# A change to a kernel

A Trainium2 kernel in raw Bass. Each change is traced through the code before it is run; then its result is given, and at the end why.

## The inputs

From the reference program:

~~~python
kernel_name = 'mk_gnn_ffn_d1_gnn_r32_b0f516'
~~~

The reference program's inputs, by name, type and shape:

~~~text
x: float32 [3125, 256]
src: int32 [53125]
dst: int32 [53125]
L0_gnn_Wq: float32 [256, 256]
L0_gnn_bq: float32 [256]
L0_gnn_Wk: float32 [256, 256]
L0_gnn_bk: float32 [256]
L0_gnn_Wv: float32 [256, 256]
L0_gnn_bv: float32 [256]
L0_gnn_Wskip: float32 [256, 256]
L0_gnn_bskip: float32 [256]
L0_gnn_ln1_g: float32 [256]
L0_gnn_ln1_b: float32 [256]
L0_gnn_W1: float32 [256, 1024]
L0_gnn_b1: float32 [1024]
L0_gnn_W2: float32 [1024, 256]
L0_gnn_b2: float32 [256]
L0_gnn_ln2_g: float32 [256]
L0_gnn_ln2_b: float32 [256]
L0_ffn_Wr: float32 [256, 8]
L0_ffn_br: float32 [8]
L0_ffn_W1: float32 [8, 256, 256]
L0_ffn_b1: float32 [8, 256]
L0_ffn_g1: float32 [8, 256]
L0_ffn_be1: float32 [8, 256]
L0_ffn_m1: float32 [8, 256]
L0_ffn_v1: float32 [8, 256]
L0_ffn_W2: float32 [8, 256, 256]
L0_ffn_b2: float32 [8, 256]
L0_ffn_g2: float32 [8, 256]
L0_ffn_be2: float32 [8, 256]
L0_ffn_m2: float32 [8, 256]
L0_ffn_v2: float32 [8, 256]
L0_ffn_Wo: float32 [8, 256, 256]
L0_ffn_bo: float32 [8, 256]
~~~

## The kernel

This version passes the check below. Parts that the changes do not touch are left out, as marked.

~~~python
from contextlib import ExitStack
import concourse.bass as bass
# ... lines 3 to 8 stand in the diff
AX = mybir.AxisListType
P = 128
N, HID, E = 3125, 256, 53125
H, D = 4, 64
FF = 4 * HID
NB, BP = 25, 125
KC = HID // P
LT = 2
TL = LT * P
TILES = (E + TL - 1) // TL
TG, TP = 2, TILES // 2
STEPS = TILES + NB - 1
CP = 8
C = STEPS // CP
SG, SP_ = 2, STEPS // 2
W = LT * CP
CR = 4
RING = CR * CP
R = H * W
HW_ = D + 1
HALFW = H * HW_
KVW = 2 * HALFW
NEG = -1.0e30
FAR = 8192.0
PV_LAG = CP + 6
SUM_LAG = CP + 8
ADD_LAG = SUM_LAG + 1
NQ, NA, NO = 4, 2, 4
GU = 5
G = NB // GU
GN = GU * BP
# ... lines 40 to 45 stand in the diff
def held(eng, turn):
    eng.sem_inc(turn, 1)
def project(nc, ctx, io, keep):
    c = ExitStack()
    with c:
        def sb(name, shape, dt=F32):
            return c.enter_context(nc.sbuf_tensor(name, shape, dt))
        def pb(name, shape):
            return c.enter_context(nc.psum_tensor(name, shape, F32))
        def sem(name):
            return ctx.enter_context(nc.semaphore(name))
        xs = sb("xs", [BP, NB, HID])
# ... lines 58 to 63 left out
        ve = sb("ve", [BP, NB])
        mh = sb("mh", [BP, NB])
        rs = sb("rs", [BP, NB])
# ... lines 67 to 81 left out
        before = sb("before", [TP, TG, NB])
# ... lines 83 to 86 left out
        first = sb("first", [NB, 1])
# ... lines 88 to 97 left out
        v1 = sb("v1", [P, LT * STEPS])
        v2 = sb("v2", [P, LT * STEPS])
# ... lines 100 to 102 left out
        psT = [pb(f"psT{b}", [P, 512]) for b in range(2)]
# ... lines 104 to 111 left out
        s_st, s_mv, s_ve, s_rs = sem("s_st"), sem("s_mv"), sem("s_ve"), sem("s_rs")
        s_xn, s_tr, s_xt, s_pr = sem("s_xn"), sem("s_tr"), sem("s_xt"), sem("s_pr")
        s_q, s_rest, s_row, s_pad = sem("s_q"), sem("s_rest"), sem("s_row"), sem("s_pad")
        s_qh, s_r1, s_qm, s_ql = sem("s_qh"), sem("s_r1"), sem("s_qm"), sem("s_ql")
        ident, iotaF, iotaP, one = keep["ident"], keep["iotaF"], keep["iotaP"], keep["one"]
        ones = keep["ones"]
        q3 = keep["q3"]
# ... lines 119 to 148 left out
            def store(t, b):
                sp.wait_ge(s_row, t + 1)
                sp.dma_start(kv_v[:, t, :], kvst[:, b, :]).then_inc(s_kvo[b], 16)
                sp.dma_start(res_v[:, t, :], resst[:, b, :]).then_inc(s_reso[b], 16)
# ... lines 153 to 185 left out
            def split(t, b, first_use):
                pool.wait_ge(s_qh, t + 1)
                nc.gpsimd.tensor_tensor(r32[:, b, :], q32[:, b, :], q3[:, 0, bass.ds(t, 1), :].rearrange("p a d -> p (a d)"),
                                        ALU.subtract).then_inc(s_r1, 1)
                pool.wait_ge(s_qm, t + 1)
                nc.gpsimd.tensor_tensor(q3[:, 2, bass.ds(t, 1), :].rearrange("p a d -> p (a d)"), r32[:, b, :],
                                        q3[:, 1, bass.ds(t, 1), :].rearrange("p a d -> p (a d)"),
                                        ALU.subtract).then_inc(s_ql, 1)
# ... lines 194 to 302 left out
            nc.vector.tensor_scalar(keep["brow"][:, :], psX[0][0:1, 0:STEPS], -1.0, None, ALU.add).then_inc(s_tab, 1)
# ... lines 304 to 371 left out
            nc.vector.tensor_copy(by_step(keep["srcI"][:, :]), as_made(psW[0][0], P))
            nc.vector.tensor_copy(by_step(keep["dstR"][:, :]), as_made(psW[0][1], P))
# ... lines 374 to 379 left out
            nc.vector.tensor_tensor(keep["valN"][:, :], v1[:, :], v2[:, :], ALU.add)
# ... lines 381 to 384 left out
                    nc.vector.tensor_copy(keep["fwd"][:, :, h, 1 + l:W + 1:LT],
                                          psT[0][0:1, l * STEPS:(l + 1) * STEPS].rearrange("p (c j) -> p c j", c=C))
                nc.vector.tensor_tensor(keep["bwd"][:, :, h, 1:W + 1], pasts[:, :, ::-1], nxt[:, :, ::-1], ALU.add)
                nc.vector.tensor_copy(keep["nxt"][:, :, h, :], nxt)
# ... lines 389 to 393 left out
def attend(nc, ctx, io, keep):
    c = ExitStack()
    with c:
        def sb(name, shape, dt=F32):
            return c.enter_context(nc.sbuf_tensor(name, shape, dt))
        def pb(name, shape):
            return c.enter_context(nc.psum_tensor(name, shape, F32))
        def sem(name):
            return ctx.enter_context(nc.semaphore(name))
        ident, iotaF, iotaP, one = keep["ident"], keep["iotaF"], keep["iotaP"], keep["one"]
        q3, acc, brow = keep["q3"], keep["acc"], keep["brow"]
        dstR, valN = keep["dstR"], keep["valN"]
# ... lines 406 to 425 left out
        carry = sb("carry", [1, H, W + 1])
        back = sb("back", [1, H, W + 1])
        iv = sb("iv", [1, H, W])
        inh = sb("inh", [1, H, W])
# ... lines 430 to 433 left out
        psQ = [pb(f"psQ{b}", [P, 512]) for b in range(NQ)]
        psA = [pb(f"psA{b}", [P, 512]) for b in range(NA)]
        psM = pb("psM", [P, 512])
        psR = pb("psR", [P, 512])
# ... lines 438 to 444 stand in the diff
        s_mv, s_mp = sem("s_maxv"), sem("s_maxp")
        s_nrow, s_exp, s_fx, s_resc = sem("s_nrow"), sem("s_exp"), sem("s_fx"), sem("s_rescaled")
        s_pv, s_oh, s_agg, s_acc = sem("s_pv"), sem("s_oh"), sem("s_agg"), sem("s_acc")
        drel_row = io["drel"].rearrange("s l -> (s l)")
        block = c.enter_context(nc.Block())
        ROUNDS = STEPS // RING
        def walk(eng, at):
            for j in range(RING):
                at(0, j, True)
            with eng.Fori(1, ROUNDS) as i:
                for j in range(RING):
                    at(i, j, False)
            for place in range(RING * ROUNDS, STEPS + ADD_LAG):
                at(place // RING, place % RING, False)
        def live(i, j, fresh, lag=0):
# ... lines 460 to 482 left out
        def _(pool):
            def at(i, j, fresh):
# ... lines 485 to 487 left out
                cc, par = CR * i + j // CP, j // CP % 2
                if j % CP == 0:
# ... lines 490 to 494 left out
                    nc.gpsimd.tensor_copy(idx[:, par, :], keep["srcI"][:, bass.ds(W * cc, W)]).then_inc(s_idx, 1)
                    nc.gpsimd.tensor_copy(stc[:, par, :, :], keep["startN"][:, bass.ds(W * cc, W)].unsqueeze(1)
                                          .broadcast_to([P, H, W])).then_inc(s_idx, 1)
                    pool.wait_ge(s_idx, 2 * cc + 2)
                    held(pool, s_turn[1])
                if not (fresh and j < CP):
                    pool.wait_ge(s_prod, step - CP + 1)
                    held(pool, s_turn[1])
                if not (fresh and j < RING - CP):
                    pool.wait_ge(s_agg, step - (RING - CP) + 1)
                    held(pool, s_turn[1])
                for k in range(LT):
                    nc.gpsimd.indirect_dma_start(
# ... lines 508 to 514 stand in the diff
            def at(i, j, fresh):
                m = CR * i + j // CP - 1
                jj = j % CP
                if staged(i, j, fresh):
                    if jj == 0:
                        act.wait_ge(s_mp, NT * m + T_IN)
                        nc.scalar.activation(nrow[:, 0:P], psM[0:R, P:2 * P], ACT.Copy).then_inc(s_nrow, 1)
                    if jj == 6:
                        act.wait_ge(s_mv, NV * m + V_FMIN)
                        nc.scalar.activation(fx[:, :], fm[:, :], ACT.Exp, scale=SCALE).then_inc(s_fx, 1)
                        act.wait_ge(s_mv, NV * m + V_DIFF)
                        out = ring[:, :, (j // CP - 1) % CR, :].rearrange("p w (h e) -> p h w e", h=H)[:, :, :, D]
                        nc.scalar.activation(out, dif[:, :, :], ACT.Exp, scale=SCALE).then_inc(s_exp, 1)
                if live(i, j, fresh, PV_LAG):
# ... lines 529 to 531 left out
                    for k in range(LT):
                        for h in range(H):
                            row = ring[:, LT * (sj % CP) + k, sj // CP, h * HW_:(h + 1) * HW_]
                            last = nc.scalar.activation(row[:, 0:D], row[:, 0:D], ACT.Copy, scale=row[:, D:HW_])
# ... lines 536 to 538 left out
        def _(pe):
            pe.wait_ge(s_set, 5)
            def expand(i, j, fresh):
                step, cc, par, jj = RING * i + j, CR * i + j // CP, j // CP % 2, j % CP
# ... lines 543 to 609 left out
        def _(dve):
# ... lines 611 to 622 left out
            def maximum(i, j, part):
# ... lines 624 to 687 left out
                if at == (6, 0):
                    dve.wait_ge(s_mp, mp + T_OUT)
                    nc.vector.tensor_tensor(dif[:, :, :], alm[:, :, :], psM[:, 256:256 + R].rearrange("p (h w) -> p h w", h=H),
                                            ALU.subtract).then_inc(s_mv, 1)
                if at == (7, 0):
                    dve.wait_ge(s_mp, mp + T_FAC)
                    at_noh = (j // CP - 1) % CR
                    nc.vector.tensor_scalar(fac[:, :], psM[0:BP, 400:400 + H], noh[:, at_noh:at_noh + 1], None,
                                            ALU.add).then_inc(s_mv, 1)
            def at(i, j, fresh):
                step = RING * i + j
                cc, q, jj = CR * i + j // CP, j // CP, j % CP
                now = staged(i, j, fresh)
                if live(i, j, fresh, ADD_LAG):
# ... lines 702 to 708 stand in the diff
                    nc.vector.tensor_tensor(prod[:, j % 2, :].rearrange("p (k d) -> p k d", k=LT),
                                            psQ[j % NQ][:, :].rearrange("p (k d) -> p k d", k=LT),
                                            ring[:, LT * jj:LT * jj + LT, q + 1, 0:HID], ALU.mult).then_inc(s_prod, 1)
                if now:
                    maximum(i, j, 0)
                if live(i, j, fresh, SUM_LAG - 1):
                    bo = step - SUM_LAG + 1
                    sj = (j - SUM_LAG + 1) % RING
                    if not (fresh and j < SUM_LAG - 1 + NO):
                        dve.wait_ge(s_agg, bo - NO + 1)
                    nc.vector.tensor_tensor(oh[:, sj % NO, :, :], iotaF[:, 0:BP].unsqueeze(1).broadcast_to([P, LT, BP]),
                                            dstR[:, bass.ds(LT * bo, LT)].unsqueeze(2).broadcast_to([P, LT, BP]),
# ... lines 721 to 725 left out
                if live(i, j, fresh, ADD_LAG):
# ... lines 727 to 732 left out
                    row = acc[:, bass.ds(blk, 1), :].rearrange("p a d -> p (a d)")
# ... lines 734 to 741 left out
                if (j - ADD_LAG + 1) % CP == 0 and live(i, j, fresh, ADD_LAG - 1):
# ... lines 743 to 748 left out
                    row = acc[:, bass.ds(blk, 1), :].rearrange("p a (h e) -> p (a h) e", h=H)
                    nc.vector.tensor_tensor(row, row, fac[:, :].unsqueeze(2).broadcast_to([BP, H, HW_]), ALU.mult).then_inc(s_resc, 1)
            walk(dve, at)
def mlp(nc, ctx, io, keep):
    c = ExitStack()
    with c:
        def sb(name, shape, dt=F32):
            return c.enter_context(nc.sbuf_tensor(name, shape, dt))
        def pb(name, shape):
# ... lines 758 to 765 stand in the diff
        b1c = sb("b1c", [P, FC])
        g1b = sb("g1b", [BP, HID])
        be1 = sb("be1", [BP, HID])
        b2b = sb("b2b", [BP, HID])
        g2b = sb("g2b", [BP, HID])
        be2 = sb("be2", [BP, HID])
# ... lines 772 to 778 left out
        hT = sb("hT", [P, KC, GN])
        gT = sb("gT", [P, FC, GN])
        st = sb("st1", [BP, GU, 6])
        mv = sb("mv1", [BP, GU, 2])
        ve = sb("ve1", [BP, 3, GU])
# ... lines 784 to 789 stand in the diff
        psF = [pb(f"psF{b}", [P, 512]) for b in range(3)]
        psO = [pb(f"psO{b}", [P, 512]) for b in range(2)]
        psB = pb("psB", [P, 512])
        s_w1, s_w2, s_row, s_half = sem("m_w1"), sem("m_w2"), sem("m_row"), sem("m_half")
        s_res, s_xin = sem("m_res"), sem("m_xin")
        s_den, s_resu, s_xinu = sem("m_den"), sem("m_resu"), sem("m_xinu")
        s_ln1, s_mv1, s_rs1, s_h, s_hb = sem("m_ln1"), sem("m_mv1"), sem("m_rs1"), sem("m_h"), sem("m_hb")
        s_ve1, s_ve2 = sem("m_ve1"), sem("m_ve2")
# ... lines 798 to 807 stand in the diff
            def group(g, fresh):
                if not fresh:
                    sp.wait_ge(s_resu, g)
                sp.dma_start(res[:, :, :], res_v[:, bass.ds(g, 1), :, :].rearrange("p g u d -> p (g u) d")).then_inc(s_res, 16)
                if not fresh:
# ... lines 813 to 843 stand in the diff
                for u in range(GU):
                    act.wait_ge(s_tr, GU * g + u + 1)
                    nc.scalar.activation(hT[:, :, u * BP:(u + 1) * BP],
                                         psT[u % 2][:, 0:KC * BP].rearrange("p (k n) -> p k n", k=KC), ACT.Copy).then_inc(s_hT, 1)
            def gelu(g, fresh):
                if not fresh:
                    act.wait_ge(s_fo, GU * g)
                for n, (m, (a, b)) in enumerate((m, ab) for m in range(FC) for ab in HALVES):
                    act.wait_ge(s_ff, 2 * FC * g + n + 1)
                    nc.scalar.activation(gT[:, m, a:b], psF[n % 3][:, 0:b - a], ACT.Gelu, bias=b1c[:, m:m + 1]).then_inc(s_ge, 1)
            columns(0)
# ... lines 855 to 860 left out
        def _(pe):
            def columns(g, fresh):
                pe.wait_ge(s_h, g + 1)
                for u in range(GU):
                    if not (fresh and u < 2):
                        pe.wait_ge(s_hT, GU * g + max(u - 1, 0))
                    for k in range(KC):
                        last = nc.tensor.transpose(psT[u % 2][:, k * BP:(k + 1) * BP], h[:, u, k * P:(k + 1) * P],
                                                   ident[0:BP, 0:BP])
                    last.then_inc(s_tr, 1)
            def first(g, fresh):
                pe.wait_ge(s_hT, GU * g + GU)
                for n, (m, (a, b)) in enumerate((m, ab) for m in range(FC) for ab in HALVES):
                    if not (fresh and n < 3):
                        pe.wait_ge(s_ge, 2 * FC * g + n - 2)
                    for k in range(KC):
                        last = nc.tensor.matmul(psF[n % 3][:, 0:b - a], w1[:, k, m * P:(m + 1) * P], hT[:, k, a:b],
                                                start=(k == 0), stop=(k == KC - 1))
                    last.then_inc(s_ff, 1)
            def second(g, fresh):
                pe.wait_ge(s_ge, 2 * FC * g + 2 * FC)
                for u in range(GU):
                    if not (fresh and u < 2):
                        pe.wait_ge(s_y, GU * g + max(u - 1, 0))
                    for m in range(FC):
                        last = nc.tensor.matmul(psO[u % 2][0:BP, 0:HID], gT[:, m, u * BP:(u + 1) * BP], w2[:, m, :],
                                                start=(m == 0), stop=(m == FC - 1))
                    last.then_inc(s_fo, 1)
            pe.wait_ge(s_row, 96)
            nc.tensor.transpose(psB[:, 0:FC], b1r[:, :], ident[0:FC, 0:FC]).then_inc(s_bt, 1)
            columns(0, True)
# ... lines 892 to 897 stand in the diff
                first(g, False)
                columns(g + 1, False)
                second(g, False)
            first(G - 1, False)
            second(G - 1, False)
        @block.vector
        def _(dve):
            wide = acc[:, :, :].rearrange("p t (h e) -> p t h e", h=H)
            nc.vector.tensor_scalar(den[:, :, :], wide[:, :, :, D], 1e-16, None, ALU.add).then_inc(s_den, 1)
# ... lines 907 to 945 left out
            def norm2(g):
# ... lines 947 to 959 left out
                for u in range(GU):
                    last = nc.vector.tensor_scalar(z[:, u, :], z[:, u, :], mv2[:, u, 0:1], rs[:, 1, u:u + 1],
# ... lines 962 to 969 left out
                nc.vector.tensor_tensor(x1[:, bass.ds(GU * g, GU), :], z[:, :, :], xin[:, :, :], ALU.add).then_inc(s_xinu, 1)
                dve.wait_ge(s_xinu, g + 1)
                held(dve, s_turn[1])
                for u in range(GU):
                    nc.vector.bn_stats(st2[:, u, :], x1[:, bass.ds(GU * g + u, 1), :].rearrange("p t d -> p (t d)")).then_inc(s_st3, 1)
                dve.wait_ge(s_st3, GU * g + GU)
                held(dve, s_turn[1])
                for u in range(GU):
                    nc.vector.bn_aggr(mvs[:, u, :], st2[:, u, :]).then_inc(s_mvs, 1)
# ... lines 979 to 984 stand in the diff
            norm2(G - 1)
def experts(nc, ctx, io, keep):
    c = ExitStack()
    with c:
        def sb(name, shape, dt=F32):
            return c.enter_context(nc.sbuf_tensor(name, shape, dt))
        def pb(name, shape):
# ... lines 992 to 1073 stand in the diff
                    if q == NJ - 2 and not last_group:
# ... lines 1075 to 1089 stand in the diff
                pe.wait_ge(s_xg, g + 1)
                for u in range(GU):
                    if u < 2 and not (isinstance(g, int) and g == 0):
                        pe.wait_ge(s_wT, 2 * g)
                    if u >= 2:
                        pe.wait_ge(s_xT, GU * g + u - 1)
                    for k in range(KC):
# ... lines 1097 to 1108 stand in the diff
                for b, us in ((0, (0, 1, 2)), (1, (3, 4))):
                    for n, u in enumerate(us):
                        last = nc.tensor.transpose(psT[b][0:NE, n * BP:(n + 1) * BP], wt[:, u, :], ident[0:BP, 0:BP])
                    last.then_inc(s_wtp, 1)
            def biases(g):
                pe.wait_ge(s_wT, 2 * g + 2)
                for u in range(GU):
                    if u < 2:
                        if not (isinstance(g, int) and g == 0):
                            pe.wait_ge(s_cb, IT * g)
                    else:
                        pe.wait_ge(s_cb, IT * g + u - 1)
                    nc.tensor.matmul(psO[u % 2][0:BP, 0:HID], wT[:, u * BP:(u + 1) * BP], bo[:, :], start=True, stop=True
# ... lines 1122 to 1149 stand in the diff
                        biases(g)
                    if (layer, e) == (1, NE - 1) and not last_group:
                        columns(g + 1)
                third(g, NE - 1)
                if not last_group:
# ... lines 1155 to 1179 stand in the diff
            def softmax(g):
                dve.wait_ge(s_lg, g + 1)
                nc.vector.tensor_tensor(lg[:, :, :], psT[0][0:BP, 256:256 + GU * NE].rearrange("p (u e) -> p u e", u=GU),
                                        br[:, :].unsqueeze(1).broadcast_to([BP, GU, NE]), ALU.add).then_inc(s_sx, 1)
# ... lines 1184 to 1186 left out
                nc.vector.tensor_tensor(lg[:, :, :], lg[:, :, :], mx[:, :].unsqueeze(2).broadcast_to([BP, GU, NE]),
                                        ALU.subtract).then_inc(s_sx, 1)
                dve.wait_ge(s_ex, g + 1)
                nc.vector.tensor_reduce(sm[:, :], ex[:, :, :], AX.X, ALU.add).then_inc(s_sm, 1)
# ... lines 1191 to 1193 left out
                nc.vector.tensor_tensor(wt[:, :, :], ex[:, :, :], mx[:, :].unsqueeze(2).broadcast_to([BP, GU, NE]),
                                        ALU.mult).then_inc(s_wt, 1)
                dve.wait_ge(s_wtp, 2 * g + 1)
                nc.vector.tensor_copy(wT[:, 0:3 * BP], psT[0][0:NE, 0:3 * BP]).then_inc(s_wT, 1)
                dve.wait_ge(s_wtp, 2 * g + 2)
                nc.vector.tensor_copy(wT[:, 3 * BP:GN], psT[1][0:NE, 0:2 * BP]).then_inc(s_wT, 1)
# ... lines 1200 to 1243 stand in the diff
    with ExitStack() as ctx:
        keep = {}
        def sb(stack, name, shape, dt=F32):
            keep[name] = stack.enter_context(nc.sbuf_tensor("k_" + name, shape, dt))
        sb(ctx, "ident", [P, P])
        sb(ctx, "iotaF", [P, P])
# ... lines 1250 to 1273 stand in the diff
def kernel(**inputs):
    import numpy as _np
    import concourse.bacc as _bacc
    from concourse import mybir as _mybir
    from concourse.bass_utils import run_bass_kernel_spmd as _run
    nc = _bacc.Bacc("TRN2", target_bir_lowering=False, num_devices=1)
    arrays, io = {}, {}
    for name in _INS:
        a = _np.ascontiguousarray(inputs[name])
        arrays[f"in_{name}"] = a
        io[name] = nc.dram_tensor(f"in_{name}", a.shape, _mybir.dt.from_np(a.dtype), kind="ExternalInput").ap()
    io["out"] = nc.dram_tensor("out_0", (N, HID), _mybir.dt.float32, kind="ExternalOutput").ap()
# ... lines 1286 to 1288 left out
~~~

## The check

Each version is built for the chip and then run in the instruction-level simulator with its race detector on. The run must end, and the outputs must be finite and agree with the reference within bounds. A version can fail by a data race, a semaphore race, a deadlock, NaN or inf, wrong values, a read of memory that it has not written, or a refusal by the build. The simulator fills memory that was never written with NaN and refuses most reads of bytes that still belong to an earlier tile. The race detector takes semaphore waits and drains, with what follows from them, as order. Queue order serves between TensorE's matmuls and transposes, except in the row-tile case below; on another engine it does not order a compute instruction's write after an earlier compute instruction's read, whatever the distance. It also counts as data races, when nothing orders them, two engines on one PSUM bank and 32-partition quadrant, reads included; two matmuls from different row tiles of one tiling mode into one bank and quadrant; and two Pool instructions in which different Q7 cores both read or both write the same 16 partitions, the cores being counted from each operand's start partition. A wait on an engine's compute instruction covers its earlier compute instructions. Most reads of SBUF or PSUM bytes last written under another tensor's name are refused, padding included.

## Change 1, to the kernel above

~~~diff
--- before.py
+++ after.py
@@ -3,6 +3,7 @@
 from concourse import mybir
 F32 = mybir.dt.float32
 BF16 = mybir.dt.bfloat16
+F32R = mybir.dt.float32r
 I32 = mybir.dt.int32
 ALU = mybir.AluOpType
 ACT = mybir.ActivationFunctionType
@@ -40,6 +41,9 @@
 HALF = 313
 HALVES = [(0, HALF), (HALF, GN)]
 NE = 8
+GNP = GN + 1
+HALVES_P = [(0, 314), (314, GNP)]
+NP = 2 * NE
 LN_EPS = 1e-5
 BN_EPS = 1e-3
 SCALE = float(D) ** -0.5
@@ -438,7 +442,7 @@
         s_set = sem("s_set")
         s_turn = [sem("s_turn_sp"), sem("s_turn_pool"), sem("s_turn_pe")]
         s_idx = sem("s_idx")
-        s_kv = [sem(f"s_kv{k}") for k in range(RING)]
+        s_kv = [sem(f"s_kv{k}") for k in range(CP)]
         s_bc = [sem(f"s_bc{b}") for b in range(2)]
         s_oht, s_noh = sem("s_oht"), sem("s_noh")
         s_qe, s_prod, s_alpha = sem("s_qe"), sem("s_prod"), sem("s_alpha")
@@ -508,7 +512,7 @@
                         out=ring[:, LT * (j % CP) + k, j // CP:j // CP + 2, :].rearrange("p t e -> p (t e)"),
                         out_offset=None, in_=io["kv"],
                         in_offset=bass.IndirectOffsetOnAxis(ap=idx[:, par, LT * (j % CP) + k:LT * (j % CP) + k + 1], axis=0)
-                    ).then_inc(s_kv[j], 16)
+                    ).then_inc(s_kv[j % CP], 16)
             walk(pool, at)
         @block.scalar
         def _(act):
@@ -702,7 +706,7 @@
                     b = step - ADD_LAG
                     blk = nc.vector.value_load(brow[0:1, bass.ds(b, 1)], min_val=0, max_val=NB - 1)
                 if live(i, j, fresh):
-                    dve.wait_ge(s_kv[j], 32 * i + 32)
+                    dve.wait_ge(s_kv[jj], 16 * LT * (cc + 1))
                     dve.wait_ge(s_qe, step + 1)
                     if not (fresh and j < 2):
                         dve.wait_ge(s_alpha, step - 1)
@@ -758,8 +762,9 @@
             return c.enter_context(nc.psum_tensor(name, shape, F32))
         def sem(name):
             return ctx.enter_context(nc.semaphore(name))
-        ident, acc, x1, mv3 = keep["ident"], keep["acc"], keep["x1"], keep["mv3"]
+        ident, acc, mv3 = keep["ident"], keep["acc"], keep["mv3"]
         FC = FF // P
+        x1 = sb("x1", [BP, NB, HID])
         w1 = sb("w1", [P, KC, FF])
         w2 = sb("w2", [P, FC, HID])
         b1r = sb("b1r", [FC, P])
@@ -784,6 +789,12 @@
         rs = sb("rs1", [BP, 3, GU])
         mh = sb("mh1", [BP, GU])
         st2 = sb("st2", [BP, GU, 6])
+        prm = sb("prm", [NP, 8, P])
+        vf = sb("vf", [P, 2, 16])
+        mhv = sb("mhv", [P, 2, 16])
+        hv = sb("hv", [NP, 2, P])
+        tmp = sb("tmp", [NP, 2, P])
+        sc = sb("sc", [NP, 4, P])
         mv2 = sb("mv2", [BP, GU, 2])
         mvs = sb("mvs", [BP, GU, 2])
         psT = [pb(f"psT2{b}", [P, 512]) for b in range(2)]
@@ -798,10 +809,13 @@
         s_tr, s_hT, s_ff, s_ge, s_fo = sem("m_tr"), sem("m_hT"), sem("m_ff"), sem("m_ge"), sem("m_fo")
         s_y, s_ln2, s_mv2, s_rs2, s_x1, s_mv3 = sem("m_y"), sem("m_ln2"), sem("m_mv2"), sem("m_rs2"), sem("m_x1"), sem("m_mv3")
         s_turn = [sem("m_turn_pool"), sem("m_turn_dve")]
-        s_mvs = sem("m_mvs")
-        s_bt, s_bc, s_st3, s_we = sem("m_bt"), sem("m_bc"), sem("m_st3"), sem("m_we")
+        s_mvs, s_ve3, s_rs3 = sem("m_mvs"), sem("m_ve3"), sem("m_rs3")
+        s_prm, s_vf, s_vs, s_hv, s_hvd, s_hvl = sem("m_prm"), sem("m_vf"), sem("m_vs"), sem("m_hv"), sem("m_hvd"), sem("m_hvl")
+        s_sc, s_tm, s_scp, s_scT = sem("m_sc"), sem("m_tm"), sem("m_scp"), sem("m_scT")
+        s_bt, s_bc, s_st3, s_x1o = sem("m_bt"), sem("m_bc"), sem("m_st3"), sem("m_x1o")
         res_v = io["res"].rearrange("(g u p) d -> p g u d", p=BP, u=GU)
         x_v = io["x"].rearrange("(g u p) d -> p g u d", p=BP, u=GU)
+        x1_v = io["x1"].rearrange("(g u p) d -> p g u d", p=BP, u=GU)
         block = c.enter_context(nc.Block())
         @block.sync
         def _(sp):
@@ -813,31 +827,52 @@
                     sp.wait_ge(s_xinu, g)
                 sp.dma_start(xin[:, :, :], x_v[:, bass.ds(g, 1), :, :].rearrange("p g u d -> p (g u) d")).then_inc(s_xin, 16)
             group(0, True)
+            for k, a in enumerate(("v1", "v2")):
+                sp.dma_start(vf[:, k, :], io["L0_ffn_" + a].rearrange("e (a b) -> (e a) b", b=16)).then_inc(s_vf, 16)
             for t, a in ((g1b, "ln1_g"), (be1, "ln1_b"), (b2b, "b2"), (g2b, "ln2_g"), (be2, "ln2_b")):
                 sp.dma_start(t[:, :], io["L0_gnn_" + a].partition_broadcast(BP)).then_inc(s_row, 16)
             sp.dma_start(b1r[:, :], io["L0_gnn_b1"].rearrange("(c p) -> c p", p=P)).then_inc(s_row, 16)
             sp.dma_start(w1[:, :, :], io["L0_gnn_W1"].rearrange("(k p) n -> p k n", p=P)).then_inc(s_w1, 16)
             sp.dma_start(w2[:, :, :], io["L0_gnn_W2"].rearrange("(k p) n -> p k n", p=P)).then_inc(s_w2, 16)
+            for k, a in enumerate(("b1", "g1", "be1", "m1", "b2", "g2", "be2", "m2")):
+                sp.dma_start(prm[:, k, :], io["L0_ffn_" + a].rearrange("e (m p) -> (e m) p", p=P)).then_inc(s_prm, 16)
+            sp.wait_ge(s_hv, 1)
+            sp.dma_start(io["roots"].rearrange("l (q b) -> q l b", b=16), vf[:, :, :]).then_inc(s_hvd, 16)
+            sp.wait_ge(s_hvd, 16)
+            sp.dma_start(hv[:, :, :], io["roots"].rearrange("l (r p) -> r l p", p=P)).then_inc(s_hvl, 16)
+            def store(g):
+                sp.wait_ge(s_xinu, g + 1)
+                sp.dma_start(x1_v[:, bass.ds(g, 1), :, :].rearrange("p g u d -> p (g u) d"),
+                             x1[:, bass.ds(GU * g, GU), :]).then_inc(s_x1o, 16)
             with sp.Fori(1, G) as g:
                 group(g, False)
-            for l, n in enumerate(("W1", "W2", "Wo")):
-                sp.dma_start(keep["we"][l][:, :, :, :], io["L0_ffn_" + n].rearrange("e (k p) n -> p e k n", p=P)).then_inc(s_we, 16)
-            sp.wait_ge(s_we, 48)
+                store(g - 1)
+            store(G - 1)
+            sp.wait_ge(s_x1o, 16 * G)
         @block.gpsimd
         def _(pool):
             nc.gpsimd.memset(mh[:, :], -0.5).then_inc(s_half, 1)
-            pool.wait_ge(s_half, 1)
-            def root(g, k, m, s_m, s_v, s_r):
+            nc.gpsimd.memset(mhv[:, :, :], -0.5).then_inc(s_half, 1)
+            pool.wait_ge(s_half, 2)
+            pool.wait_ge(s_vf, 32)
+            nc.gpsimd.tensor_scalar(vf[:, :, :], vf[:, :, :], BN_EPS, None, ALU.add).then_inc(s_vs, 1)
+            pool.wait_ge(s_vs, 1)
+            nc.gpsimd.tensor_tensor(vf[:, :, :], vf[:, :, :], mhv[:, :, :], ALU.pow).then_inc(s_hv, 1)
+            def root(g, k, m, s_m, s_v, s_r, out=None):
                 pool.wait_ge(s_m, GU * g + GU)
                 held(pool, s_turn[0])
                 nc.gpsimd.tensor_scalar(ve[:, k, :], m[:, :, 1], LN_EPS, None, ALU.add).then_inc(s_v, 1)
                 pool.wait_ge(s_v, g + 1)
-                nc.gpsimd.tensor_tensor(rs[:, k, :], ve[:, k, :], mh[:, :], ALU.pow).then_inc(s_r, 1)
+                nc.gpsimd.tensor_tensor(rs[:, k, :] if out is None else out, ve[:, k, :], mh[:, :], ALU.pow).then_inc(s_r, 1)
+            def root3(g):
+                root(g, 2, mvs, s_mvs, s_ve3, s_rs3, keep["rs3"][:, bass.ds(GU * g, GU)])
             root(0, 0, mv, s_mv1, s_ve1, s_rs1)
             with pool.Fori(0, G - 1) as g:
                 root(g + 1, 0, mv, s_mv1, s_ve1, s_rs1)
                 root(g, 1, mv2, s_mv2, s_ve2, s_rs2)
+                root3(g)
             root(G - 1, 1, mv2, s_mv2, s_ve2, s_rs2)
+            root3(G - 1)
         @block.scalar
         def _(act):
             def columns(g):
@@ -892,6 +927,11 @@
             pe.wait_ge(s_w1, 16)
             first(0, True)
             pe.wait_ge(s_w2, 16)
+            pe.wait_ge(s_bc, 1)
+            pe.wait_ge(s_sc, 6)
+            for k in range(4):
+                last = nc.tensor.transpose(psB[:, 64 + k * NP:64 + (k + 1) * NP], sc[:, k, :], ident[0:NP, 0:NP])
+            last.then_inc(s_scp, 1)
             columns(1, False)
             second(0, True)
             with pe.Fori(1, G - 1) as g:
@@ -979,6 +1019,19 @@
                 dve.wait_ge(s_mvs, GU * g + GU)
                 nc.vector.tensor_copy(mv3[:, bass.ds(GU * g, GU), :], mvs[:, :, :]).then_inc(s_mv3, 1)
             norm1(0, True)
+            dve.wait_ge(s_prm, 128)
+            dve.wait_ge(s_hvl, 16)
+            for l in range(2):
+                nc.vector.tensor_tensor(sc[:, 2 * l, :], prm[:, 4 * l + 1, :], hv[:, l, :], ALU.mult).then_inc(s_sc, 1)
+                nc.vector.tensor_tensor(tmp[:, l, :], prm[:, 4 * l, :], prm[:, 4 * l + 3, :], ALU.subtract).then_inc(s_sc, 1)
+            dve.wait_ge(s_sc, 4)
+            for l in range(2):
+                nc.vector.tensor_tensor(tmp[:, l, :], tmp[:, l, :], sc[:, 2 * l, :], ALU.mult).then_inc(s_tm, 1)
+            dve.wait_ge(s_tm, 2)
+            for l in range(2):
+                nc.vector.tensor_tensor(sc[:, 2 * l + 1, :], tmp[:, l, :], prm[:, 4 * l + 2, :], ALU.add).then_inc(s_sc, 1)
+            dve.wait_ge(s_scp, 1)
+            nc.vector.tensor_copy(keep["scT"][:, :, :], psB[:, 64:64 + 4 * NP].rearrange("p (k n) -> p k n", k=4)).then_inc(s_scT, 1)
             with dve.Fori(0, G - 1) as g:
                 norm1(g + 1, False)
                 norm2(g)
@@ -992,82 +1045,125 @@
             return c.enter_context(nc.psum_tensor(name, shape, F32))
         def sem(name):
             return ctx.enter_context(nc.semaphore(name))
-        ident, x1, mv3 = keep["ident"], keep["x1"], keep["mv3"]
-        we = keep["we"]
-        NP = 2 * NE
-        prm = sb("prm", [NP, 10, P])
-        sc = sb("sc", [NP, 4, P])
-        tmp = sb("tmp", [NP, 2, P])
-        hv = sb("hv", [NP, 2, P])
-        scT = sb("scT", [P, 4, NP])
+        ident, mv3, rs3, scT = keep["ident"], keep["mv3"], keep["rs3"], keep["scT"]
+        wh = [sb(f"wh{l}", [P, NE, KC, HID], F32R) for l in range(3)]
+        wl = [sb(f"wl{l}", [P, NE, KC, HID], F32R) for l in range(3)]
+        we = sb("we", [P, 2, 3, KC, HID])
         wr = sb("wr", [P, KC, NE])
+        wrh = sb("wrh", [P, KC, NE], F32R)
+        wrl = sb("wrl", [P, KC, NE], F32R)
         br = sb("br", [BP, NE])
         bo = sb("bo", [NE, HID])
-        ve3 = sb("ve3", [BP, NB])
-        rs3 = sb("rs3", [BP, NB])
-        mh3 = sb("mh3", [BP, NB])
         xg = sb("xg", [BP, GU, HID])
-        xT = sb("xT", [P, KC, GN])
+        xres = sb("xres", [BP, GU, HID])
+        xf = sb("xf", [P, 2, KC, BP])
+        xh = sb("xh", [P, KC, GNP], F32R)
+        xl = sb("xl", [P, KC, GNP], F32R)
         lg = sb("lg", [BP, GU, NE])
         mx = sb("mx", [BP, GU])
         ex = sb("ex", [BP, GU, NE])
         sm = sb("sm", [BP, GU])
         wt = sb("wt", [BP, GU, NE])
         wT = sb("wT", [NE, GN])
-        h1 = sb("h1", [P, 2, KC, GN])
-        h2 = sb("h2", [P, 2, KC, GN])
+        hf = sb("hf", [P, 4, 314])
+        h1h = sb("h1h", [P, 2, KC, GNP], F32R)
+        h1l = sb("h1l", [P, 2, KC, GNP], F32R)
+        h2h = sb("h2h", [P, KC, GNP], F32R)
+        h2l = sb("h2l", [P, KC, GNP], F32R)
         o = sb("o", [BP, GU, HID])
         psT = [pb(f"psT3{b}", [P, 512]) for b in range(2)]
         psF = [pb(f"psF3{b}", [P, 512]) for b in range(4)]
         psO = [pb(f"psO3{b}", [P, 512]) for b in range(2)]
-        s_prm, s_wr, s_half = sem("e_prm"), sem("e_wr"), sem("e_half")
-        s_ve, s_rs, s_sc, s_hv, s_scp, s_scT = sem("e_ve"), sem("e_rs"), sem("e_sc"), sem("e_hv"), sem("e_scp"), sem("e_scT")
+        s_wr, s_pad, s_wh, s_wl, s_wrs = sem("e_wr"), sem("e_pad"), sem("e_wh"), sem("e_wl"), sem("e_wrs")
+        s_xl, s_rl = sem("e_xl"), sem("e_rl")
+        s_we, s_xgl, s_xrl = [sem("e_we0"), sem("e_we1")], sem("e_xgl"), sem("e_xrl")
         s_xg, s_tr, s_xT, s_lg = sem("e_xg"), sem("e_tr"), sem("e_xT"), sem("e_lg")
         s_sx, s_ex, s_wt, s_wtp, s_wT = sem("e_sx"), sem("e_ex"), sem("e_wt"), sem("e_wtp"), sem("e_wT")
         s_sm, s_tm = sem("e_sm"), sem("e_tm")
+        s_turn = sem("e_turn_pool")
         s_f, s_r, s_l3, s_cb, s_out = sem("e_f"), sem("e_r"), sem("e_l3"), sem("e_cb"), sem("e_out")
+        x1_v = io["x1"].rearrange("(g u p) d -> p g u d", p=BP, u=GU)
         out_v = io["out"].rearrange("(g u p) d -> p g u d", p=BP, u=GU)
         jobs = [(1, 0)] + [j for e in range(NE) for j in (([(1, e + 1)] if e + 1 < NE else []) + [(2, e)])]
         NJ = len(jobs)
         JF = 4
-        parts = [(m, a, b) for m in range(KC) for a, b in HALVES]
+        parts = [(m, a, b) for m in range(KC) for a, b in HALVES_P]
         IT = GU * (NE + 1)
         block = c.enter_context(nc.Block())
         @block.sync
         def _(sp):
-            for k, n in enumerate(("b1", "g1", "be1", "m1", "v1", "b2", "g2", "be2", "m2", "v2")):
-                sp.dma_start(prm[:, k, :], io["L0_ffn_" + n].rearrange("e (m p) -> (e m) p", p=P)).then_inc(s_prm, 16)
+            def load(g, to, s):
+                sp.dma_start(to[:, :, :], x1_v[:, bass.ds(g, 1), :, :].rearrange("p g u d -> p (g u) d")).then_inc(s, 16)
+            def weights(e):
+                if e >= 2:
+                    sp.wait_ge(s_wl, 3 * e - 3)
+                for l, a in enumerate(("W1", "W2", "Wo")):
+                    sp.dma_start(we[:, e % 2, l, :, :], io["L0_ffn_" + a][e].rearrange("(k p) n -> p k n", p=P)).then_inc(s_we[e % 2], 16)
+            load(0, xg, s_xgl)
+            weights(0)
             sp.dma_start(wr[:, :, :], io["L0_ffn_Wr"].rearrange("(k p) e -> p k e", p=P)).then_inc(s_wr, 16)
             sp.dma_start(br[:, :], io["L0_ffn_br"].partition_broadcast(BP)).then_inc(s_wr, 16)
             sp.dma_start(bo[:, :], io["L0_ffn_bo"]).then_inc(s_wr, 16)
-            with sp.Fori(0, G) as g:
+            weights(1)
+            load(0, xres, s_xrl)
+            sp.wait_ge(s_tr, GU)
+            load(1, xg, s_xgl)
+            for e in range(2, NE):
+                weights(e)
+            def group(g, left):
+                if left >= 1:
+                    sp.wait_ge(s_cb, IT * g + GU)
+                    load(g + 1, xres, s_xrl)
+                if left >= 2:
+                    sp.wait_ge(s_tr, GU * g + 2 * GU)
+                    load(g + 2, xg, s_xgl)
                 sp.wait_ge(s_cb, IT * g + IT)
                 sp.dma_start(out_v[:, bass.ds(g, 1), :, :].rearrange("p g u d -> p (g u) d"), o[:, :, :]).then_inc(s_out, 16)
+            with sp.Fori(0, G - 2) as g:
+                group(g, 2)
+            group(G - 2, 1)
+            group(G - 1, 0)
             sp.wait_ge(s_out, 16 * G)
         @block.gpsimd
         def _(pool):
-            nc.gpsimd.memset(mh3[:, :], -0.5).then_inc(s_half, 1)
-            nc.gpsimd.memset(hv[:, :, :], -0.5).then_inc(s_half, 1)
-            nc.gpsimd.tensor_scalar(ve3[:, :], mv3[:, :, 1], LN_EPS, None, ALU.add).then_inc(s_ve, 1)
-            pool.wait_ge(s_half, 2)
-            pool.wait_ge(s_ve, 1)
-            nc.gpsimd.tensor_tensor(rs3[:, :], ve3[:, :], mh3[:, :], ALU.pow).then_inc(s_rs, 1)
-            pool.wait_ge(s_prm, 160)
-            for l in range(2):
-                nc.gpsimd.tensor_scalar(tmp[:, l, :], prm[:, 5 * l + 4, :], BN_EPS, None, ALU.add).then_inc(s_ve, 1)
-            pool.wait_ge(s_ve, 3)
-            nc.gpsimd.tensor_tensor(hv[:, :, :], tmp[:, :, :], hv[:, :, :], ALU.pow).then_inc(s_hv, 1)
+            nc.gpsimd.memset(xf[:, 0, 0, 0:2], 0.0).then_inc(s_pad, 1)
+            pool.wait_ge(s_pad, 1)
+            for t in (xh, xl):
+                nc.gpsimd.tensor_copy(t[:, :, GN:GNP], xf[:, 0, 0:1, 0:2].rearrange("p a n -> p n a")).then_inc(s_pad, 1)
+            def columns(g):
+                for u in range(GU):
+                    pool.wait_ge(s_xT, GU * g + u + 1)
+                    held(pool, s_turn)
+                    nc.gpsimd.tensor_tensor(xl[:, :, u * BP:(u + 1) * BP], xf[:, u % 2, :, :], xh[:, :, u * BP:(u + 1) * BP],
+                                            ALU.subtract).then_inc(s_xl, 1)
+            def group(g, last_group):
+                for q, (layer, e) in enumerate(jobs):
+                    if q == NJ - 2 and not last_group:
+                        columns(g + 1)
+                    for n, (m, a, b) in enumerate(parts):
+                        pool.wait_ge(s_r, JF * NJ * g + JF * q + n + 1)
+                        held(pool, s_turn)
+                        high = h1h[:, e % 2, m, a:b] if layer == 1 else h2h[:, m, a:b]
+                        low = h1l[:, e % 2, m, a:b] if layer == 1 else h2l[:, m, a:b]
+                        nc.gpsimd.tensor_tensor(low, hf[:, n, 0:b - a], high, ALU.subtract).then_inc(s_rl, 1)
+            columns(0)
+            with pool.Fori(0, G - 1) as g:
+                group(g, False)
+            group(G - 1, True)
         @block.scalar
         def _(act):
-            def columns(g):
+            def columns(g, fresh=False):
                 for u in range(GU):
                     act.wait_ge(s_tr, GU * g + u + 1)
-                    nc.scalar.activation(xT[:, :, u * BP:(u + 1) * BP],
-                                         psT[u % 2][:, 0:KC * BP].rearrange("p (k n) -> p k n", k=KC), ACT.Copy).then_inc(s_xT, 1)
+                    if not (fresh and u < 2):
+                        act.wait_ge(s_xl, GU * g + u - 1)
+                    ps = psT[u % 2][:, 0:KC * BP].rearrange("p (k n) -> p k n", k=KC)
+                    nc.scalar.activation(xh[:, :, u * BP:(u + 1) * BP], ps, ACT.Copy)
+                    nc.scalar.activation(xf[:, u % 2, :, :], ps, ACT.Copy).then_inc(s_xT, 1)
             def router(g):
                 act.wait_ge(s_sx, 3 * g + 3)
                 nc.scalar.activation(ex[:, :, :], lg[:, :, :], ACT.Exp).then_inc(s_ex, 1)
-            def group(g, last_group):
+            def group(g, fresh, last_group):
                 for q, (layer, e) in enumerate(jobs):
                     if q == 1:
                         router(g)
@@ -1075,15 +1171,20 @@
                         columns(g + 1)
                     for n, (m, a, b) in enumerate(parts):
                         act.wait_ge(s_f, JF * NJ * g + JF * q + n + 1)
-                        to = (h1 if layer == 1 else h2)[:, e % 2, m, a:b]
+                        if not (fresh and q == 0):
+                            act.wait_ge(s_rl, JF * NJ * g + JF * (q - 1) + n + 1)
+                        high = h1h[:, e % 2, m, a:b] if layer == 1 else h2h[:, m, a:b]
                         col = 2 * e + m
-                        nc.scalar.activation(to, psF[n][:, 0:b - a], ACT.Relu, bias=scT[:, 2 * layer - 1, col:col + 1],
-                                             scale=scT[:, 2 * layer - 2, col:col + 1]).then_inc(s_r, 1)
-            columns(0)
-            act.wait_ge(s_scT, 1)
-            with act.Fori(0, G - 1) as g:
-                group(g, False)
-            group(G - 1, True)
+                        for out in (high, hf[:, n, 0:b - a]):
+                            last = nc.scalar.activation(out, psF[n][:, 0:b - a], ACT.Relu, bias=scT[:, 2 * layer - 1, col:col + 1],
+                                                        scale=scT[:, 2 * layer - 2, col:col + 1])
+                        last.then_inc(s_r, 1)
+            act.wait_ge(s_pad, 3)
+            columns(0, True)
+            group(0, True, False)
+            with act.Fori(1, G - 1) as g:
+                group(g, False, False)
+            group(G - 1, False, True)
         @block.tensor
         def _(pe):
             def columns(g):
@@ -1097,12 +1198,19 @@
                         last = nc.tensor.transpose(psT[u % 2][:, k * BP:(k + 1) * BP], xg[:, u, k * P:(k + 1) * P],
                                                    ident[0:BP, 0:BP])
                     last.then_inc(s_tr, 1)
+            def split_product(out, ws, xs, first=True, last=True):
+                n = [(k, i) for k in range(KC) for i in ((1, 0), (0, 1), (0, 0))]
+                n.sort(key=lambda ki: ki[1] == (0, 0))
+                for at, (k, (iw, ix)) in enumerate(n):
+                    mm = nc.tensor.matmul(out, ws(k)[iw], xs(k)[ix], start=(at == 0), stop=(at == len(n) - 1))
+                return mm
             def router(g):
                 pe.wait_ge(s_xT, GU * g + GU)
-                for u in range(GU):
-                    for k in range(KC):
-                        last = nc.tensor.matmul(psT[0][0:BP, 256 + u * NE:256 + (u + 1) * NE], xT[:, k, u * BP:(u + 1) * BP],
-                                                wr[:, k, :], start=(k == 0), stop=(k == KC - 1))
+                pe.wait_ge(s_xl, GU * g + GU)
+                for u in range(GU):
+                    c0, c1 = u * BP, (u + 1) * BP
+                    last = split_product(psT[0][0:BP, 256 + u * NE:256 + (u + 1) * NE],
+                                         lambda k: (xh[:, k, c0:c1], xl[:, k, c0:c1]), lambda k: (wrh[:, k, :], wrl[:, k, :]))
                 last.then_inc(s_lg, 1)
             def weights(g):
                 pe.wait_ge(s_wt, g + 1)
@@ -1122,28 +1230,31 @@
                                      ).then_inc(s_l3, 1)
             def third(g, e):
                 q = jobs.index((2, e))
-                pe.wait_ge(s_r, JF * NJ * g + JF * q + JF)
+                pe.wait_ge(s_rl, JF * NJ * g + JF * q + JF)
+                if isinstance(g, int) and g == 0:
+                    pe.wait_ge(s_wl, 3 * e + 3)
                 for u in range(GU):
                     n = GU * (e + 1) + u
+                    c0, c1 = u * BP, (u + 1) * BP
                     pe.wait_ge(s_cb, IT * g + n - 1)
-                    for k in range(KC):
-                        last = nc.tensor.matmul(psO[n % 2][0:BP, 0:HID], h2[:, e % 2, k, u * BP:(u + 1) * BP],
-                                                we[2][:, e, k, :], start=(k == 0), stop=(k == KC - 1))
-                    last.then_inc(s_l3, 1)
+                    split_product(psO[n % 2][0:BP, 0:HID], lambda k: (h2h[:, k, c0:c1], h2l[:, k, c0:c1]),
+                                  lambda k: (wh[2][:, e, k, :], wl[2][:, e, k, :])).then_inc(s_l3, 1)
             def group(g, fresh, last_group):
                 for q, (layer, e) in enumerate(jobs):
                     if layer == 2 and e >= 1:
                         third(g, e - 1)
                     if layer == 2:
-                        pe.wait_ge(s_r, JF * NJ * g + JF * jobs.index((1, e)) + JF)
+                        pe.wait_ge(s_rl, JF * NJ * g + JF * jobs.index((1, e)) + JF)
+                    if fresh:
+                        pe.wait_ge(s_wl, 3 * e + layer)
                     for n, (m, a, b) in enumerate(parts):
                         if q or not fresh:
                             pe.wait_ge(s_r, JF * NJ * g + JF * (q - 1) + n + 1)
-                        for k in range(KC):
-                            x = xT[:, k, a:b] if layer == 1 else h1[:, e % 2, k, a:b]
-                            last = nc.tensor.matmul(psF[n][:, 0:b - a], we[layer - 1][:, e, k, m * P:(m + 1) * P], x,
-                                                    start=(k == 0), stop=(k == KC - 1))
-                        last.then_inc(s_f, 1)
+                        split_product(
+                            psF[n][:, 0:b - a],
+                            lambda k: (wh[layer - 1][:, e, k, m * P:(m + 1) * P], wl[layer - 1][:, e, k, m * P:(m + 1) * P]),
+                            lambda k: (xh[:, k, a:b], xl[:, k, a:b]) if layer == 1
+                            else (h1h[:, e % 2, k, a:b], h1l[:, e % 2, k, a:b])).then_inc(s_f, 1)
                     if q == 1:
                         weights(g)
                     if q == 2:
@@ -1155,25 +1266,18 @@
                     router(g + 1)
             columns(0)
             pe.wait_ge(s_wr, 48)
+            pe.wait_ge(s_wrs, 2)
             router(0)
-            pe.wait_ge(s_sc, 6)
-            for k in range(4):
-                last = nc.tensor.transpose(psO[0][:, k * NP:(k + 1) * NP], sc[:, k, :], ident[0:NP, 0:NP])
-            last.then_inc(s_scp, 1)
-            pe.wait_ge(s_scT, 1)
             group(0, True, False)
             with pe.Fori(1, G - 1) as g:
                 group(g, False, False)
             group(G - 1, False, True)
         @block.vector
         def _(dve):
-            dve.wait_ge(s_rs, 1)
-            def normal(g, fresh):
-                if not fresh:
-                    dve.wait_ge(s_tr, GU * g)
-                for u in range(GU):
-                    row = x1[:, bass.ds(GU * g + u, 1), :].rearrange("p t d -> p (t d)")
-                    last = nc.vector.tensor_scalar(xg[:, u, :], row,
+            def normal(g):
+                dve.wait_ge(s_xgl, 16 * g + 16)
+                for u in range(GU):
+                    last = nc.vector.tensor_scalar(xg[:, u, :], xg[:, u, :],
                                                    mv3[:, bass.ds(GU * g + u, 1), 0:1].rearrange("p t s -> p (t s)"),
                                                    rs3[:, bass.ds(GU * g + u, 1)], ALU.subtract, ALU.mult)
                 last.then_inc(s_xg, 1)
@@ -1200,44 +1304,47 @@
             def sums(g, fresh):
                 if not fresh:
                     dve.wait_ge(s_out, 16 * g)
+                dve.wait_ge(s_xrl, 16 * g + 16)
                 for n in range(IT):
                     u, e = n % GU, n // GU - 1
+                    if fresh and u == 0 and e + 3 < NE:
+                        split(e + 3)
                     dve.wait_ge(s_l3, IT * g + n + 1)
                     ps = psO[n % 2][0:BP, 0:HID]
                     if e < 0:
-                        nc.vector.tensor_tensor(o[:, u, :], ps, x1[:, bass.ds(GU * g + u, 1), :].rearrange("p t d -> p (t d)"),
-                                                ALU.add).then_inc(s_cb, 1)
+                        nc.vector.tensor_tensor(o[:, u, :], ps, xres[:, u, :], ALU.add).then_inc(s_cb, 1)
                     else:
                         dve.wait_ge(s_cb, IT * g + n + 1 - GU)
                         nc.vector.scalar_tensor_tensor(out=o[:, u, :], in0=ps, scalar=wt[:, u, e:e + 1], in1=o[:, u, :],
                                                        op0=ALU.mult, op1=ALU.add).then_inc(s_cb, 1)
-            normal(0, True)
-            dve.wait_ge(s_hv, 1)
-            dve.wait_ge(s_prm, 160)
-            for l in range(2):
-                nc.vector.tensor_tensor(sc[:, 2 * l, :], prm[:, 5 * l + 1, :], hv[:, l, :], ALU.mult).then_inc(s_sc, 1)
-                nc.vector.tensor_tensor(tmp[:, l, :], prm[:, 5 * l, :], prm[:, 5 * l + 3, :], ALU.subtract).then_inc(s_sc, 1)
-            dve.wait_ge(s_sc, 4)
-            for l in range(2):
-                nc.vector.tensor_tensor(tmp[:, l, :], tmp[:, l, :], sc[:, 2 * l, :], ALU.mult).then_inc(s_tm, 1)
-            dve.wait_ge(s_tm, 2)
-            for l in range(2):
-                nc.vector.tensor_tensor(sc[:, 2 * l + 1, :], tmp[:, l, :], prm[:, 5 * l + 2, :], ALU.add).then_inc(s_sc, 1)
-            dve.wait_ge(s_scp, 1)
-            nc.vector.tensor_copy(scT[:, :, :], psO[0][:, 0:4 * NP].rearrange("p (k n) -> p k n", k=4)).then_inc(s_scT, 1)
+            def split(e):
+                for l in range(3):
+                    dve.wait_ge(s_we[e % 2], 48 * (e // 2) + 48)
+                    nc.vector.tensor_copy(wh[l][:, e, :, :], we[:, e % 2, l, :, :]).then_inc(s_wh, 1)
+                for l in range(3):
+                    dve.wait_ge(s_wh, 3 * e + l + 1)
+                    nc.vector.tensor_tensor(wl[l][:, e, :, :], we[:, e % 2, l, :, :], wh[l][:, e, :, :], ALU.subtract).then_inc(s_wl, 1)
+            normal(0)
+            split(0)
             dve.wait_ge(s_wr, 48)
+            nc.vector.tensor_copy(wrh[:, :, :], wr[:, :, :]).then_inc(s_wrs, 1)
+            dve.wait_ge(s_wrs, 1)
+            nc.vector.tensor_tensor(wrl[:, :, :], wr[:, :, :], wrh[:, :, :], ALU.subtract).then_inc(s_wrs, 1)
+            split(1)
             softmax(0)
-            normal(1, False)
+            normal(1)
             sums(0, True)
             with dve.Fori(1, G - 1) as g:
                 softmax(g)
-                normal(g + 1, False)
+                normal(g + 1)
                 sums(g, False)
             softmax(G - 1)
             sums(G - 1, False)
 def build(nc, io):
     io = dict(io)
     io["kv"] = nc.dram_tensor("kv_rows", [N, KVW], F32, kind="Internal").ap()
+    io["roots"] = nc.dram_tensor("variance_roots", [2, NE * HID], F32, kind="Internal").ap()
+    io["x1"] = nc.dram_tensor("after_graph_layer", [N, HID], F32, kind="Internal").ap()
     io["res"] = nc.dram_tensor("residual", [N, HID], F32, kind="Internal").ap()
     io["rec"] = nc.dram_tensor("tile_records", [TILES, 3 * TL], F32, kind="Internal").ap()
     io["drel"] = nc.dram_tensor("step_destinations", [STEPS, TL], BF16, kind="Internal").ap()
@@ -1250,24 +1357,24 @@
         sb(ctx, "iotaP", [P, 1])
         sb(ctx, "one", [1, 1])
         sb(ctx, "ones", [P, 1])
-        sb(ctx, "acc", [BP, NB, H * HW_])
-        with ExitStack() as graph:
-            sb(graph, "q3", [BP, 3, NB, HID], BF16)
-            sb(graph, "brow", [1, STEPS], I32)
-            sb(graph, "srcI", [P, LT * STEPS], I32)
-            for n in ("dstR", "startN", "valN"):
-                sb(graph, n, [P, LT * STEPS])
-            for n in ("fwd", "bwd"):
-                sb(graph, n, [1, C, H, W + 1], BF16)
-            sb(graph, "nxt", [1, C, H, W], BF16)
-            project(nc, ctx, io, keep)
-            attend(nc, ctx, io, keep)
-        with ExitStack() as dense:
-            sb(dense, "x1", [BP, NB, HID])
-            sb(dense, "mv3", [BP, NB, 2])
-            keep["we"] = [dense.enter_context(nc.sbuf_tensor(f"k_we{l}", [P, NE, KC, HID], F32)) for l in range(3)]
+        sb(ctx, "mv3", [BP, NB, 2])
+        sb(ctx, "rs3", [BP, NB])
+        sb(ctx, "scT", [P, 4, NP])
+        with ExitStack() as summed:
+            sb(summed, "acc", [BP, NB, HALFW])
+            with ExitStack() as graph:
+                sb(graph, "q3", [BP, 3, NB, HID], BF16)
+                sb(graph, "brow", [1, STEPS], I32)
+                sb(graph, "srcI", [P, LT * STEPS], I32)
+                for n in ("dstR", "startN", "valN"):
+                    sb(graph, n, [P, LT * STEPS])
+                for n in ("fwd", "bwd"):
+                    sb(graph, n, [1, C, H, W + 1], BF16)
+                sb(graph, "nxt", [1, C, H, W], BF16)
+                project(nc, ctx, io, keep)
+                attend(nc, ctx, io, keep)
             mlp(nc, ctx, io, keep)
-            experts(nc, ctx, io, keep)
+        experts(nc, ctx, io, keep)
 _INS = ["x", "src", "dst"] + ["L0_gnn_" + n for n in (
     "Wq", "bq", "Wk", "bk", "Wv", "bv", "Wskip", "bskip", "ln1_g", "ln1_b", "W1", "b1", "W2", "b2", "ln2_g", "ln2_b")] + [
     "L0_ffn_" + n for n in ("Wr", "br", "W1", "b1", "g1", "be1", "m1", "v1", "W2", "b2", "g2", "be2", "m2", "v2", "Wo", "bo")]
~~~

### Trace

1. Inventory.
 - Constants: F32R, GNP=626, HALVES_P (0,314),(314,626), NP=16.
 - attend: s_kv shrinks from 32 to 8 semaphores, with increment and wait re-indexed.
 - mlp: x1 becomes local; adds prm, vf, mhv, hv, tmp, sc, DRAM `roots` and `x1`, root3 on Pool writing rs3, scT through psB[:,64:128].
 - experts: wh/wl pairs in F32R, staging `we`, xg and xres loaded from DRAM, xf, xh/xl, hf, h1h/h1l, h2h/h2l; Pool makes the low parts xl, h1l and h2l; `split_product` on PE.
 - build: lifetimes move; mv3, rs3, scT become outermost.

2. s_kv sharing. STEPS = 208+24 = 232, C = 29, ROUNDS = 7. Step 0 puts 32 on s_kv[0] and DVE waits 16*2*(0+1) = 32. Step 8 adds 32 more, and the wait is 64. Can step 8's gathers run beside step 0's and fill its count? Pool has `pool.wait_ge(s_prod, step - CP + 1)`, at step 8 s_prod>=1, and product 0 itself waited for s_kv[0]>=32. Step 231: jj=7, cc=28, wait 928 = 29*32. No mixing is possible.

3. Semaphore count: attend drops 24, mlp gains 13 and loses 1, experts gains 11 and loses 8. The net is -9, so the limit comes no nearer.

4. Variance roots in mlp. vf takes 8*256 = 2048 values as 128x16; both loads give s_vf 32. Pool adds epsilon, waits s_vs, and raises to -0.5 after s_half>=2. SP waits s_hv, stores roots, waits s_hvd 16, then loads hv. That wait orders the DRAM write before its read, as the Trainium skill's DMA page requires. Row r=2e+m of hv matches prm's "(e m) p". prm has 8 loads, 128. s_sc gets 4, then 2; PE waits 6. tmp's rewrite follows s_sc>=4, and sc's odd rows follow s_tm>=2. Every read has its writer.

5. Can the new waits lock up mlp? PE waits s_sc 6 after first(0). DVE computes sc after norm1(0), whose h feeds columns(0) and first(0), and DVE then waits s_scp. PE needs no norm1(1) before issuing those transposes. The psB reader for b1 is covered by s_bc>=1; its increment stands in left-out lines. SP waits s_hv before group(1), and Pool produces s_hv before any root. No cycle shows.

6. root3 is a new Pool reader of mvs. Does DVE's bn_aggr for g+1 overwrite it too early? Pool order is root(g+1,0), root(g,1), root3(g), root(g+2,0), root(g+1,1). norm2(g+1) uses rs[:,1], made by root(g+1,1), queued behind root3(g). Its s_rs2 wait lies in left-out lines, but the kernel needed it before the change. A wait on that Pool instruction covers the earlier read. The same chain through s_mvs covers ve[:,2] being rewritten. rs3 slices are disjoint: 0:5 up to 20:25.

7. x1 storage. store(g) waits s_xinu>=g+1, incremented by the add that writes x1; stores run for 0..3 in the loop and 4 after it, and SP waits s_x1o 80. Experts reads DRAM x1 in the next block, after that wait.

8. Space in experts per partition: wh+wl 98304, we 12288, xg+xres+o 15360, xf 2000, xh+xl 10016, hf 5024, h1 pair 20032, h2 pair 10016, and about 4.3 KB for the rest. The total is near 177 KB, well under 208 KiB. The graph phase grows by 556 B, and its whole cannot be formed. PSUM: 2+4+2 = 8 banks.

9. Weight staging. weights(e) waits s_wl>=3e-3, which for e=2 is 3: split(0) finished. split(e) waits s_we[e%2] at 48*(e//2)+48, so e=7 gives 192 = four sets of 48. DVE splits 0 and 1, then inside sums(0) runs split(2) before n=0, split(3) before n=5, up to split(7) at e=4. PE needs s_wl 3e+1 at job (1,e). Job (1,3), q=5, needs split(3), which follows the bias sums fed at q=2. For (1,7), q=13, split(7) follows the sums of e=3, whose third precedes (2,4) at q=10. The cycle is open. SP waits s_tr 5 before weights(2), and columns(0) needs only xg, ACT and Pool.

10. xg and xres. load(1,xg) waits s_tr 5, after PE has read group 0. In the loop, load(g+2) waits s_tr 5g+10; groups 2, 3, 4 are loaded for g=0, 1, 2. xres(g+1) waits s_cb 45g+5, after all five bias sums; the loop gives 1..3 and group(3,1) gives 4. DVE waits 16g+16 each time, with one load in flight per semaphore.

11. xf slots alternate by u%2, but GU=5, so u=4 and the next u=0 share slot 0. The ACT wait there is s_xl>=5g'-1, while the last reader needs 5g'. Is that a race? PE's router(g) waited `s_xl, GU * g + GU` before anything of group g, and s_tr of g+1 comes after it, so ACT's s_tr wait carries the missing count. Closed by the router's wait. Column 625 of xh and xl is written by Pool: memset, s_pad 1, then two copies of [128,2,1]; ACT waits s_pad 3 before touching xf.

12. hf[n]: ACT waits s_rl for the previous job's same part, 64g+4(q-1)+n+1; at g=1, q=0 that is 61+n, the last job of group 0. h1h has two slots: (1,2) overwrites e=0 after s_f of (1,2), which PE issues after (2,0). h2h now has one slot: third(e-1) is issued before (2,e)'s products, and PE matmuls complete in program order, so s_f of (2,e) proves the old reads done. The low parts follow s_r, so they are later still. PE waits s_rl before (2,e) and before third.

13. Circular wait at q=14: PE issues columns(g+1) after (1,7); ACT and Pool both enter columns(g+1) at q==14, after finishing q=13. At u=2 PE waits for ACT's u=0, and ACT waits for Pool's u=0. normal(g+1) precedes sums(g), and s_wT 2(g+1) comes from softmax(g). It progresses.

14. Products: order (1,0),(0,1) for both k, then (0,0) twice; start on the first only, stop on the sixth. Hi*hi plus both cross terms leaves only lo*lo out. The lambdas are used inside the same iteration, so no late binding. Widths 314, 312, 256 and 8 are even and within one bank. The stationary slices of 125 F32R columns start at odd offsets such as 125; they are element aligned, and the Trainium skill states no evenness rule for F32R. All F32R operands are written as F32R by compute instructions, none by DMA. Pool touches only SBUF here.

15. Weighing: no certain fault was found. The riskiest new access is ACT's overwrite of the single-slot h2h, closed by `act.wait_ge(s_f, ...)` behind third(g, e-1) in PE order; next is xf slot 0 across groups, closed by the router's s_xl wait. What remains is a build refusal over F32R operand shapes or graph-phase space. The forecast is a pass.

Verdict before the run: it passes the check (chance of passing: 77 in 100).

### Result

The version passed the check.

## Why change 1 passed

A near version failed with a semaphore race:

~~~text
SemaphoreRace: DVE (I-14242) waits for semaphore $215 e_we >= 48, which can be met by SP (I-9894) (incremented it to 16), SP (I-9895) (incremented it to 32), SP (I-9896) (incremented it to 48) and also by SP (I-9900) (incremented it to 64), SP (I-9901) (incremented it to 80), SP (I-9902) (incremented it to 96): on hardware the wait may pass after either.
~~~

From that version to this one:

~~~diff
--- before.py
+++ after.py
@@ -1077,5 +1077,5 @@
         s_wr, s_pad, s_wh, s_wl, s_wrs = sem("e_wr"), sem("e_pad"), sem("e_wh"), sem("e_wl"), sem("e_wrs")
         s_xl, s_rl = sem("e_xl"), sem("e_rl")
-        s_we, s_xgl, s_xrl = sem("e_we"), sem("e_xgl"), sem("e_xrl")
+        s_we, s_xgl, s_xrl = [sem("e_we0"), sem("e_we1")], sem("e_xgl"), sem("e_xrl")
         s_xg, s_tr, s_xT, s_lg = sem("e_xg"), sem("e_tr"), sem("e_xT"), sem("e_lg")
         s_sx, s_ex, s_wt, s_wtp, s_wT = sem("e_sx"), sem("e_ex"), sem("e_wt"), sem("e_wtp"), sem("e_wT")
@@ -1099,5 +1099,5 @@
                     sp.wait_ge(s_wl, 3 * e - 3)
                 for l, a in enumerate(("W1", "W2", "Wo")):
-                    sp.dma_start(we[:, e % 2, l, :, :], io["L0_ffn_" + a][e].rearrange("(k p) n -> p k n", p=P)).then_inc(s_we, 16)
+                    sp.dma_start(we[:, e % 2, l, :, :], io["L0_ffn_" + a][e].rearrange("(k p) n -> p k n", p=P)).then_inc(s_we[e % 2], 16)
             load(0, xg, s_xgl)
             weights(0)
@@ -1320,5 +1320,5 @@
             def split(e):
                 for l in range(3):
-                    dve.wait_ge(s_we, 48 * e + 48)
+                    dve.wait_ge(s_we[e % 2], 48 * (e // 2) + 48)
                     nc.vector.tensor_copy(wh[l][:, e, :, :], we[:, e % 2, l, :, :]).then_inc(s_wh, 1)
                 for l in range(3):
~~~

The easiest place to break is the start of the weight staging. SP issues `weights(0)`, three small loads and `weights(1)` with no wait between them, since `if e >= 2` guards the only one. Both sets are therefore in flight when DVE's `split(0)` waits.

In the near version all six loads raise one `s_we`, and `dve.wait_ge(s_we, 48 * e + 48)` is 48 for `split(0)`. The message lists I-9894 to I-9896 (to 48) and I-9900 to I-9902 (to 96) as able to meet it. These are likely `weights(0)` and `weights(1)`; the gap of three ids fits the `wr`, `br` and `bo` loads.

The deciding rule is in the message and in the Trainium skill's DMA page: DMAs in flight on one semaphore can fill each other's count. The page asks for one semaphore per in-flight slot.

The passing version counts on `s_we[e % 2]` and waits for `48 * (e // 2) + 48`. Set 2 reuses `s_we[0]` only after `sp.wait_ge(s_wl, 3 * e - 3)` sees 3, when `split(0)` has passed its wait of 48. Set 3 needs 6, and set 7 ends `s_we[1]` at 192. The same wait keeps the `we` slot from being overwritten before the low parts are made.

The trace in hindsight. The forecast was right. Step 9 decided it: it counts 48 per set and slot, takes `s_wl` 3 as "split(0) finished", and reaches 192 at e=7. It does not say that `weights(0)` and `weights(1)` are in flight together, which is why a wait for 48 on one shared semaphore is ambiguous.

Steps 5 and 6 rest partly on left-out lines, the `s_bc` increment and the `s_rs2` wait. The result settles for the build and the simulator the doubts of step 15 on F32R operand shapes and graph-phase space. It also bears out steps 2, 10 and 11 in the simulator. No chip run is shown.

To carry over. When loads are double-buffered, find the sets issued with no wait between them and, where a wait is to count one set alone, check that each has its own semaphore. Then check that a set reusing a semaphore is issued only after the wait on the previous set has passed or after the previous set's increments have landed.
